# A change to a kernel

A Trainium2 kernel in raw Bass. Each change is traced through the code before it is run; then its result is given, and at the end why.

## The inputs

From the reference program:

~~~python
kernel_name = 'mk_conv_preact_d2_conv_nchw512_361ed1'
~~~

The reference program's inputs, by name, type and shape:

~~~text
x: float32 [8, 512, 32, 32]
L0_conv_Wqkv: float32 [512, 1536]
L0_conv_bqkv: float32 [1536]
L0_conv_Wout: float32 [512, 512]
L0_conv_bout: float32 [512]
L1_conv_ln_w: float32 [512]
L1_conv_ln_b: float32 [512]
L1_conv_wq: float32 [8, 64, 64]
L1_conv_wk: float32 [8, 64, 64]
L1_conv_wv: float32 [8, 64, 64]
L1_conv_w_out: float32 [512, 512]
L1_conv_b_out: float32 [512]
L1_conv_off_dw_w: float32 [64, 1, 6, 6]
L1_conv_off_dw_b: float32 [64]
L1_conv_off_pw_w: float32 [2, 64]
L1_conv_cpb_w1: float32 [128, 2]
L1_conv_cpb_b1: float32 [128]
L1_conv_cpb_w2: float32 [128, 128]
L1_conv_cpb_b2: float32 [128]
L1_conv_cpb_w3: float32 [1, 128]
L1_conv_cpb_b3: float32 [1]
~~~

## The kernel

This version passes the check below. Parts that the changes do not touch are left out, as marked.

~~~python
from contextlib import ExitStack
import concourse.bass as bass
from concourse import mybir
ALU = mybir.AluOpType
ACT = mybir.ActivationFunctionType
F32 = mybir.dt.float32
F32R = mybir.dt.float32r
BF16 = mybir.dt.bfloat16
AX = mybir.AxisListType
P = 128
B, C, HW = 8, 512, 1024
CT = C // P
HEADS, D = 8, 64
PAIRS = HEADS // 2
KT = HW // P
TILES = HEADS * KT
GROUP_TILES = 8
WIN = 16
PX = 64
PTS = 4
PXT = HW // P
GN_EPS, LN_EPS = 1e-5, 1e-6
UNITS = WIN * PTS // 2
ROWS = 7
SEG = WIN * PTS * C // 4
QSTEP, KSTEP = 4, 5
def ring_uses():
    names = [("v", n) for n in range(4)] + [("q", 0), ("k", 0), ("s", 0), ("s", 1)]
    for m in range(TILES):
        if m + 2 < TILES:
            names.append(("s", m + 2))
        if m // 16 + 1 < PAIRS and m % 16 == QSTEP:
            names.append(("q", m // 16 + 1))
        if m // 16 + 1 < PAIRS and m % 16 == KSTEP:
            names.append(("k", m // 16 + 1))
    names += [("o0", n) for n in range(CT)]
    names += [("tp", n) for n in range(4)] + [("tc", n) for n in range(CT)] + [("lq", n) for n in range(CT)]
    names += [("kv", 0), ("kvp", 0), ("sim", 0)]
    names += [("h2", n) for n in range(UNITS)] + [("bt", 0)]
    names += [("at", n) for n in range(CT)] + [("av", n) for n in range(CT)] + [("o1", n) for n in range(CT)]
    return {name: n for n, name in enumerate(names)}
USE = ring_uses()
assert len(USE) % 2 == 0
RING_PER = len(USE) // 2
DVE_STEPS = 39
def build(nc, x, wqkv, bqk, bv, wo0, bo0, lnw, lnb, wqT, wkT, wvT, woT, bo1, dww, dwb, pwT,
          w1T, b1, w2T, b2, w3c, b3, c_ident, c_gavg, c_gxy, c_grid, out):
    with ExitStack() as ctx:
        def sb(name, shape, dt=F32):
            return ctx.enter_context(nc.sbuf_tensor(name, shape, dt))
        def sem(name):
            return ctx.enter_context(nc.semaphore(name))
        W = sb("w_qkv", [P, CT, 3 * C])
        WO0 = sb("w_out0", [P, CT, C])
        WO1 = sb("w_out1", [P, CT, C])
        WQB = sb("wq_blocks", [P, CT, P])
        WKB = sb("wk_blocks", [P, CT, P])
        WVB = sb("wv_blocks", [P, CT, P])
        BQK = sb("b_qk", [P, 8])
        VB = sb("b_v", [P, C])
        BO0 = sb("b_out0", [P, CT])
        BO1 = sb("b_out1", [P, CT])
        LNW = sb("ln_w", [P, C])
        LNB = sb("ln_b", [P, C])
        CW = sb("conv_w", [P, 36])
        CB = sb("conv_b", [P, 1])
        PWZ = sb("off_pw", [P, 4])
# ... lines 68 to 77 left out
        IDENT = sb("ident", [P, P])
        GAVG = sb("group_average", [P, P])
        GXY = sb("point_grid", [64, 16])
        GRID = sb("pixel_grid", [64, 16])
        NEGHALF = sb("neg_half", [P, 8])
        ONES = sb("ones", [P, SEG * 4 // P], BF16)
        X = sb("x_image", [P, CT, HW])
        QK = sb("qk_stacks", [P, 2, 3, 2, HW], F32R)
        arena = sb("arena", [P, 19456])
        V = arena[:, 0:4096].rearrange("p (t c) -> p t c", c=C)
        PB = arena[:, 4096:7168].rearrange("p (n k) -> p n k", n=3)
        PT = arena[:, 7168:15360].rearrange("p (h t q) -> p h t q", h=2, t=KT)
        OT = arena[:, 15360:19456].rearrange("p (t q) -> p t q", t=CT)
        A = arena[:, 0:4096].rearrange("p (t q) -> p t q", t=CT)
        XP = arena[:, 4096:8192].rearrange("p (t c) -> p t c", t=PXT)
        OL = arena[:, 4096:8192].rearrange("p (t q) -> p t q", t=CT)
        Q1 = arena[:, 8192:12288].rearrange("p (t q) -> p t q", t=CT)
        AZ = arena[:, 8192:12288]
        RR = arena[:, 12288:16384].bitcast(BF16)
        PROD = arena[:, 12288:15488].rearrange("p (n e) -> p n e", n=2)
        YS = arena[:, 12288:14336].rearrange("p (n q) -> p n q", n=2)
        H2 = arena[:, 16384:19456].rearrange("p (n q) -> p n q", n=3)
        E = arena[0:64, 16384:17920].bitcast(BF16).rearrange("p (b c) -> p b c", b=6)
        LNI = arena[0:64, 18432:18688].rearrange("p (a b) -> p a b", a=2)
        LNO = arena[0:64, 18688:18944].rearrange("p (a b) -> p a b", a=2)
        HAT = arena[0:64, 18944:19072].rearrange("p (a b) -> p a b", b=8)
        BSR = arena[:, 16384:16896]
        BS = arena[:, 16896:17152].rearrange("p (b t e) -> p b t e", b=PXT, t=CT)
        XR = PB
        H1H = QK[:, 0, 0]
        H1L = QK[:, 0, 1]
        PAUSE = sb("pause_dve", [P, 1])
        POOL_PAUSE = sb("pause_pool", [P, 1])
        PW = sb("pixel_weights", [P, C])
        BNS = sb("bn_stats", [P, CT, 2, 6])
        GST = sb("channel_stats", [P, CT, 2])
        GSS = sb("group_stats", [P, CT, 2])
        SQ = sb("mean_squares", [P, CT])
        GVE = sb("group_var", [P, CT])
        GRS = sb("group_rstd", [P, CT])
        LVE = sb("ln_var", [P, PXT])
        LRS = sb("ln_rstd", [P, PXT])
        LNS = sb("ln_bn", [P, PXT, 6])
        LMV = sb("ln_mean_var", [P, PXT, 2])
        NM = sb("neg_max", [P, TILES])
        SS = sb("exp_sums", [P, TILES])
        RC = sb("recips", [P, GROUP_TILES])
        RT = sb("recips_T", [GROUP_TILES, P])
        RB = sb("recips_b", [P, 512])
        T4 = sb("conv_sums", [P, 256])
        TG = sb("conv_gelu", [P, CT, 64])
        OFF = sb("offsets", [64, 16])
        VXY = sb("vgrid", [64, 16])
        IXY = sb("sample_xy", [64, 16])
        WT = sb("pixel_weights_T", [P, PXT, CT, 16])
        KV = sb("sampled", [P, CT, 64])
        KZ = sb("k_blocks", [P, CT, WIN, 8])
        VZ = sb("v_blocks", [P, CT, P])
        FP = sb("log_parts", [64, 3, P], BF16)
        FR = sb("log_rest", [64, P])
        SM = sb("sim", [P, PXT * CT, 8])
        SMX = sb("sim_max", [P, 64])
        SMS = sb("sim_sum", [P, 64])
        BIG = ctx.enter_context(nc.psum_tensor("big", [P, 2, HW], F32))
        TB = ctx.enter_context(nc.psum_tensor("turned", [P, 2, 512], F32))
        OB = ctx.enter_context(nc.psum_tensor("out_acc", [P, 512], F32))
        MB = ctx.enter_context(nc.psum_tensor("misc", [P, 512], F32))
        rows_dram = nc.dram_tensor("mlp_rows", [ROWS, WIN * PTS * C], BF16).ap()
        w1_dram = nc.dram_tensor("mlp_w1_dram", [3, ROWS, P], BF16).ap()
        zeroed = sem("zeroed")
# ... lines 148 to 153 left out
        free = [sem("ring_free0"), sem("ring_free1")]
# ... lines 155 to 160 left out
        q_hi = sem("q_hi")
        k_hi = sem("k_hi")
        dup = sem("dup")
        mx = sem("mx")
        t_full = [sem("turned_full0"), sem("turned_full1")]
        t_free = [sem("turned_free0"), sem("turned_free1")]
        av_full = sem("av_full")
        ot_done = sem("ot_done")
        rc_done = sem("rc_done")
        rc_turned = sem("rc_turned")
        rt_done = sem("rt_done")
        rb_full = sem("rb_full")
        rb_done = sem("rb_done")
# ... lines 174 to 199 left out
        y_out = [sem("y_out0"), sem("y_out1")]
        dve_step = sem("dve_step")
        pool_step = sem("pool_step")
        def slot(name):
            return BIG[:, USE[name] % 2]
        def wait_full(eng, name, i):
            eng.wait_ge(full[USE[name] % 2], i * RING_PER + USE[name] // 2 + 1)
        def wait_free(eng, name, i):
            eng.wait_ge(free[USE[name] % 2], i * RING_PER + USE[name] // 2 + 1)
        def wait_emptied(eng, name, i):
            eng.wait_ge(free[USE[name] % 2], i * RING_PER + USE[name] // 2 + 2)
        def filled(ins, name):
            ins.then_inc(full[USE[name] % 2], 1)
        def freed(ins, name):
            ins.then_inc(free[USE[name] % 2], 1)
        def az_window(w):
            at = AZ[w * 64:(w + 1) * 64, w * 4:w * 4 + 1]
            return bass.AP(at.tensor, at.offset, [[at.ap[0][0], 64], [C + 8, PXT], [64, 8], [1, 4]])
        block = ctx.enter_context(nc.Block())
        @block.sync
        def _(sp):
# ... lines 221 to 231 left out
            for dst, src in loads:
                sp.dma_start(dst, src).then_inc(w_in, 16)
            sp.wait_ge(zeroed, 1)
            padded = [(W3Z[:, 31:32], w3c)]
            for h in range(2):
# ... lines 237 to 240 left out
            for dst, src in padded:
                sp.dma_start(dst, src).then_inc(w_in, 16)
            assert len(loads) + len(padded) == N_LOADS
            sp.wait_ge(w1_split, 1)
            for j in range(3):
                sp.dma_start(w1_dram[:, 2 * j:2 * j + 2].rearrange("i c m -> c i m"),
                             WB1P[0:2]).then_inc(w1_out, 16)
            sp.dma_start(w1_dram[:, 6:7].rearrange("i c m -> c i m"), WB1P[2:3]).then_inc(w1_out, 16)
            sp.dma_start(rows_dram[6].rearrange("(p n) -> p n", p=P), ONES[:]).then_inc(w1_out, 16)
            sp.wait_ge(w1_out, 16 * 5)
            for s in range(4):
                sp.dma_start(W1R[32 * s:32 * s + 3 * ROWS], w1_dram.rearrange("i b m -> (i b) m")).then_inc(w1_in, 16)
            with sp.Fori(0, B) as i:
                xi = x[i].rearrange("(t p) n -> p t n", p=P)
                yi = out[i].rearrange("(t p) n -> p t n", p=P)
                assert USE[("o1", CT - 1)] == len(USE) - 1
                sp.wait_ge(free[1], i * RING_PER + 1)
                sp.dma_start(X[:], xi).then_inc(x_in, 16)
                for p in range(PAIRS):
                    wait_emptied(sp, ("k", p), i)
                    for part in (1, 2):
                        for h in range(2):
                            own, other = slice(64 * h, 64 * h + 64), slice(64 - 64 * h, 128 - 64 * h)
                            sp.dma_start(QK[other, p % 2, part, h].bitcast(F32),
                                         QK[own, p % 2, part, h].bitcast(F32)).then_inc(dup, 16)
                sp.wait_ge(t_full[1], i * TILES + TILES + 3)
                for t in range(CT):
                    if t >= 2:
                        wait_emptied(sp, ("o0", t - 2), i)
                    sp.dma_start(XR[:, t % 2], xi[:, t]).then_inc(xr_in[t % 2], 16)
                sp.wait_ge(e_done, i + 1)
                sp.dma_start(rows_dram[0:6].rearrange("b (p n) -> p b n", p=64), E).then_inc(rows_out, 16)
                sp.wait_ge(rows_out, i * 16 + 16)
                for s in range(4):
                    for d in range(3):
                        sp.dma_start(RR[32 * s + ROWS * d:32 * s + ROWS * d + ROWS],
                                     rows_dram[:, SEG * s:SEG * (s + 1)]).then_inc(rows_in, 16)
                for t in range(CT):
                    wait_emptied(sp, ("o1", t), i)
                    sp.dma_start(yi[:, t], YS[:, t % 2]).then_inc(y_out[t % 2], 16)
            for s in range(2):
                sp.wait_ge(y_out[s], 16 * B * CT // 2 + 16)
        @block.gpsimd
        def _(pool):
            pool.memset(NEGHALF[:], -0.5).then_inc(pool_step, 1)
            pool.wait_ge(pool_step, 1)
            with pool.Fori(0, B) as i:
                def rstd(dst, src, n, ready, done, k):
                    pool.wait_ge(ready, k)
                    pool.tensor_tensor(dst, src, NEGHALF[:, 0:n], ALU.pow).then_inc(done, 1)
                rstd(GRS[:], GVE[:], CT, gn_var, gn_rstd, i * 2 + 1)
                rstd(GRS[:], GVE[:], CT, gn_var, gn_rstd, i * 2 + 2)
# ... lines 293 to 297 left out
        def _(pe):
            def project(name, i, weights, n0, moving):
                wait_free(pe, name, i)
                for n in range(2):
                    for k in range(CT):
                        mm = pe.matmul(slot(name)[:, 512 * n:512 * n + 512], weights[:, k, n0:n0 + P],
                                       moving[:, k, 512 * n:512 * n + 512], start=(k == 0), stop=(k == CT - 1))
                filled(mm, name)
            def scores(m, i):
                p, hf, h, j = m // 16, m // 8 % 2, m // 4 % 2, m % 4
                wait_free(pe, ("s", m), i)
                if m % 16 == 0:
                    pe.wait_ge(dup, (i * PAIRS + p + 1) * 64)
                q0 = 512 * hf + 128 * j
                for n in range(2):
                    for part in (1, 2):
                        mm = pe.matmul(slot(("s", m))[:, 512 * n:512 * n + 512], QK[:, p % 2, 0, h, q0:q0 + P],
                                       QK[:, p % 2, part, h, 512 * n:512 * n + 512],
                                       start=(part == 1), stop=(part == 2))
                filled(mm, ("s", m))
            def turn(m, i):
                wait_emptied(pe, ("s", m), i)
                for half in range(2):
                    pe.wait_ge(t_free[half], i * TILES + m + 1)
                    for k in range(4):
                        kt = 4 * half + k
                        mm = pe.transpose(TB[:, half, k * P:(k + 1) * P], PB[:, m % 3, kt * P:(kt + 1) * P], IDENT[:])
                    mm.then_inc(t_full[half], 1)
            def value_product(g, i):
                p = g // 2
                pe.wait_ge(t_free[0], i * TILES + 8 * g + 9)
                pe.wait_ge(t_free[1], i * TILES + 8 * g + 9)
                pe.wait_ge(ot_done, i * 8 + g + 1)
                for kt in range(KT):
                    for h in range(2):
                        hc = (2 * p + h) * D
                        mm = pe.matmul(OB[D * h:D * h + D, :], V[:, kt, hc:hc + D], PT[:, h, kt],
                                       start=(kt == 0), stop=(kt == KT - 1))
                mm.then_inc(av_full, 1)
                pe.wait_ge(rc_done, i * 8 + g + 1)
                pe.transpose(MB[0:8, 0:P], RC[:], IDENT[:]).then_inc(rc_turned, 1)
            def spread_recips(g, i):
                pe.wait_ge(rt_done, i * 8 + g + 1)
                for j in range(4):
                    for h in range(2):
                        row = 4 * h + j
                        mm = pe.matmul(MB[D * h:D * h + D, P * j:P * (j + 1)],
                                       IDENT[0:8, row:row + 1].broadcast_to([8, D]), RT[:],
                                       start=(j == 0), stop=True, skip_group_check=True)
                mm.then_inc(rb_full, 1)
# ... lines 348 to 350 left out
            with pe.Fori(0, B) as i:
# ... lines 352 to 365 left out
                scores(0, i)
                scores(1, i)
                for m in range(TILES):
                    turn(m, i)
                    if m + 2 < TILES:
                        scores(m + 2, i)
                    nxt = m // 16 + 1
                    if nxt < PAIRS and m % 16 == QSTEP:
                        project(("q", nxt), i, W, P * nxt, X)
                    if nxt < PAIRS and m % 16 == KSTEP:
                        project(("k", nxt), i, W, C + P * nxt, X)
                    if m % 8 == 0 and m:
                        value_product(m // 8 - 1, i)
                    if m % 8 == 1 and m > 1:
                        spread_recips(m // 8 - 1, i)
                value_product(7, i)
                spread_recips(7, i)
                pe.wait_ge(ot_done, i * 8 + 9)
# ... lines 384 to 443 left out
                def mlp1(u):
                    if u:
                        pe.wait_ge(h1_done, i * UNITS + u)
                    for w in range(2):
                        row = 2 * u + w
                        s, o = row // 16, row % 16 * 512
                        rows = slice(32 * s, 32 * s + 3 * ROWS)
                        mm = pe.matmul(TB[:, w], W1R[rows], RR[rows, o:o + 512], start=True, stop=True)
                    mm.then_inc(h1_full, 1)
                def mlp2(u):
                    wait_free(pe, ("h2", u), i)
                    pe.wait_ge(h1_done, i * UNITS + u + 1)
                    ops = ((W2H, H1H), (W2H, H1L), (W2L, H1H))
                    for n, (w, h) in enumerate(ops):
                        for c in range(2):
                            mm = pe.matmul(slot(("h2", u))[:, 512 * c:512 * c + 512], w[:],
                                           h[:, u % 2, 512 * c:512 * c + 512], start=(n == 0), stop=(n == 2))
                    filled(mm, ("h2", u))
                def mlp3(v):
                    wait_emptied(pe, ("h2", 2 * v), i)
                    wait_emptied(pe, ("h2", 2 * v + 1), i)
                    for j in range(4):
                        mm = pe.matmul(OB[32 * j:32 * j + 32, :], W3Z[:, 31 - v:63 - v],
                                       H2[:, (2 * v + j // 2) % 3, 512 * (j % 2):512 * (j % 2) + 512],
                                       start=(v == 0), stop=(v == WIN - 1), skip_group_check=True)
                    mm.then_inc(l3_done, 1)
# ... lines 470 to 502 left out
        def _(act):
            with act.Fori(0, B) as i:
                def high(name, part, first, p, done):
                    wait_full(act, (name, p), i)
                    for h in range(2):
                        rows = slice(64 * h, 64 * h + 64)
                        a = act.activation(QK[rows, p % 2, part, h], slot((name, p))[rows], ACT.Identity,
                                           bias=BQK[rows, first + p:first + p + 1])
                    a.then_inc(done, 1)
                def exp(m):
                    act.wait_ge(mx, i * TILES + m + 1)
                    act.wait_ge(t_full[1], i * TILES + m + 1)
                    freed(act.activation(PB[:, m % 3], slot(("s", m)), ACT.Exp, bias=NM[:, m:m + 1],
                                         accum_out=SS[:, m:m + 1]), ("s", m))
                def copy_turned(m):
                    act.wait_ge(t_full[0], i * TILES + m + 1)
                    if m % 8 == 0 and m:
                        act.wait_ge(av_full, i * 8 + m // 8)
                    h, j = m // 4 % 2, m % 4
                    act.activation(PT[:, h, 0:4, P * j:P * j + P], TB[:, 0].rearrange("p (k q) -> p k q", k=4),
                                   ACT.Copy).then_inc(t_free[0], 1)
                def copy_recips(g):
                    act.wait_ge(rc_turned, i * 8 + g + 1)
                    act.activation(RT[:], MB[0:8, 0:P], ACT.Copy).then_inc(rt_done, 1)
                def copy_spread(g):
                    act.wait_ge(rb_full, i * 8 + g + 1)
                    act.activation(RB[:], MB[:], ACT.Copy).then_inc(rb_done, 1)
                high("q", 0, 0, 0, q_hi)
                high("k", 1, 4, 0, k_hi)
                for m in range(-1, TILES):
                    if m + 1 < TILES:
                        exp(m + 1)
                    if m >= 0:
                        copy_turned(m)
                        nxt = m // 16 + 1
                        if nxt < PAIRS and m % 16 == QSTEP:
                            high("q", 0, 0, nxt, q_hi)
                        if nxt < PAIRS and m % 16 == KSTEP:
                            high("k", 1, 4, nxt, k_hi)
                        if m % 8 == 0 and m:
                            copy_recips(m // 8 - 1)
                        if m % 8 == 1 and m > 1:
                            copy_spread(m // 8 - 1)
                copy_recips(7)
                copy_spread(7)
# ... lines 548 to 560 left out
                act.wait_ge(off_full, i + 1)
                act.activation(OFF[:], MB[0:64, 0:16], ACT.Tanh).then_inc(off_done, 1)
                act.wait_ge(log_in, i + 1)
                act.activation(LNO.rearrange("p a b -> p (a b)"), LNI.rearrange("p a b -> p (a b)"),
                               ACT.Ln, bias=1.0).then_inc(log_out, 1)
                def relu1(u):
                    act.wait_ge(h1_full, i * UNITS + u + 1)
                    if u >= 2:
                        wait_full(act, ("h2", u - 2), i)
                    act.activation(H1H[:, u % 2], TB[:].rearrange("p s n -> p (s n)"), ACT.Relu).then_inc(h1_hi, 1)
                relu1(0)
                for u in range(UNITS):
# ... lines 573 to 579 left out
                act.wait_ge(l3_done, i * WIN + WIN)
                act.activation(BSR, OB[:], ACT.Identity, bias=B3[:, 0:1]).then_inc(bsr_done, 1)
                act.wait_ge(sm_in, i + 1)
                act.activation(SM[:].rearrange("p a b -> p (a b)"), SM[:].rearrange("p a b -> p (a b)"),
                               ACT.Exp).then_inc(sm_exp, 1)
                for t in (0, 2):
                    wait_full(act, ("at", t), i)
# ... lines 587 to 593 left out
        def _(dve):
# ... lines 595 to 597 left out
            for s in (free[0], free[1], t_free[0], t_free[1], ot_done):
                dve.sem_inc(s, 1)
            dve.sem_inc(t_full[1], 3)
# ... lines 601 to 604 left out
            def setup(ins):
                steps[0] += 1
                ins.then_inc(dve_step, 1)
                dve.wait_ge(dve_step, steps[0])
# ... lines 609 to 615 left out
            setup(dve.tensor_copy(W2H[:], W2[:]))
            dve.tensor_tensor(W2L[:], W2[:], W2H[:].bitcast(F32), ALU.subtract).then_inc(w_ready, 1)
            first = steps[0]
            with dve.Fori(0, B) as i:
                n_steps = [0]
                def link(ins):
                    n_steps[0] += 1
                    ins.then_inc(dve_step, 1)
                    dve.wait_ge(dve_step, i * DVE_STEPS + first + n_steps[0])
                def group_stats(k):
                    for t in range(CT):
                        for s in range(2):
                            ins = dve.bn_stats(BNS[:, t, s], X[:, t, 512 * s:512 * s + 512])
                    link(ins)
                    dve.memset(PAUSE[:], 0.0)
                    for t in range(CT):
                        ins = dve.bn_aggr(GST[:, t], BNS[:, t].rearrange("p s e -> p (s e)"))
                    link(ins)
                    link(dve.tensor_tensor(SQ[:], GST[:, :, 0], GST[:, :, 0], ALU.mult))
                    dve.tensor_tensor(GST[:, :, 1], GST[:, :, 1], SQ[:], ALU.add).then_inc(gn_in, 1)
                    dve.wait_ge(gn_sum, i * 2 + k + 1)
                    link(dve.tensor_copy(GSS[:].rearrange("p t s -> p (t s)"), MB[:, 0:8]))
                    link(dve.tensor_tensor(SQ[:], GSS[:, :, 0], GSS[:, :, 0], ALU.mult))
                    link(dve.tensor_tensor(GVE[:], GSS[:, :, 1], SQ[:], ALU.subtract))
                    dve.tensor_scalar(GVE[:], GVE[:], 0.0, GN_EPS, ALU.max, ALU.add).then_inc(gn_var, 1)
                    dve.wait_ge(gn_rstd, i * 2 + k + 1)
                def low(name, part, first_b, p, hi):
                    dve.wait_ge(hi, i * PAIRS + p + 1)
                    wait_full(dve, (name, p), i)
                    for h in range(2):
                        own, other = slice(64 * h, 64 * h + 64), slice(64 - 64 * h, 128 - 64 * h)
                        dst = QK[other, p % 2, 0, h] if name == "q" else QK[own, p % 2, 2, h]
                        ins = dve.scalar_tensor_tensor(out=dst, in0=slot((name, p))[own],
                                                       scalar=BQK[own, first_b + p:first_b + p + 1],
                                                       in1=QK[own, p % 2, part, h].bitcast(F32),
                                                       op0=ALU.add, op1=ALU.subtract)
                    freed(ins, (name, p))
                def row_max(m):
                    wait_full(dve, ("s", m), i)
                    dve.tensor_reduce(NM[:, m:m + 1], slot(("s", m)), AX.X, ALU.max, negate=True).then_inc(mx, 1)
                def copy_turned(m):
                    dve.wait_ge(t_full[1], i * TILES + m + 4)
                    if m % 8 == 0 and m:
                        dve.wait_ge(av_full, i * 8 + m // 8)
                    h, j = m // 4 % 2, m % 4
                    dve.tensor_copy(PT[:, h, 4:8, P * j:P * j + P], TB[:, 1].rearrange("p (k q) -> p k q", k=4))\
                        .then_inc(t_free[1], 1)
                def recips(g):
                    for m in (8 * g + 6, 8 * g + 7):
                        wait_emptied(dve, ("s", m), i)
                    dve.reciprocal(RC[:], SS[:, 8 * g:8 * g + 8]).then_inc(rc_done, 1)
                def outputs(g):
                    dve.wait_ge(rb_done, i * 8 + g + 1)
                    dve.wait_ge(av_full, i * 8 + g + 1)
                    dve.tensor_tensor(OT[:, g // 2, 512 * (g % 2):512 * (g % 2) + 512], OB[:], RB[:], ALU.mult)\
                        .then_inc(ot_done, 1)
# ... lines 672 to 681 left out
                low("k", 1, 4, 0, k_hi)
                for m in range(-1, TILES):
                    if m + 1 < TILES:
                        row_max(m + 1)
                    if m >= 0:
                        if m % 8 == 0 and m:
                            recips(m // 8 - 1)
                        copy_turned(m)
                        nxt = m // 16 + 1
                        if nxt < PAIRS and m % 16 == QSTEP + 1:
                            low("q", 0, 0, nxt, q_hi)
                        if nxt < PAIRS and m % 16 == KSTEP + 1:
                            low("k", 1, 4, nxt, k_hi)
                        if m % 8 == 2 and m > 2:
                            outputs(m // 8 - 1)
                recips(7)
                outputs(7)
# ... lines 699 to 719 left out
                link(ins)
                dve.tensor_scalar(LVE[:], LMV[:, :, 1], LN_EPS, None, ALU.add).then_inc(ln_var, 1)
                dve.wait_ge(ln_rstd, i + 1)
                for r in range(PXT):
# ... lines 724 to 732 left out
                for s in range(2):
                    dve.wait_ge(y_out[s], i * 32 + 16)
                for n in range(4):
                    oy, ox = n // 2, n % 2
# ... lines 737 to 806 left out
                def low1(u):
                    dve.wait_ge(h1_hi, i * UNITS + u + 1)
                    dve.scalar_tensor_tensor(out=H1L[:, u % 2], in0=TB[:].rearrange("p s n -> p (s n)"), scalar=0.0,
                                             in1=H1H[:, u % 2].bitcast(F32), op0=ALU.max, op1=ALU.subtract)\
                        .then_inc(h1_done, 1)
# ... lines 812 to 855 left out
N_LOADS = 22 + 9
def windowed(ap):
    return ap.rearrange("p (a b y x) -> p a y b x", a=4, b=4, y=8)
def raster(ap):
    return ap.rearrange("p (a y b x) -> p a y b x", a=4, y=8, b=4)
def kernel(**inputs):
# ... lines 862 to 865 left out
    def tiles(a):
        return np.ascontiguousarray(a.reshape(-1, P).T)
    part = np.arange(P)
    group = (part[:, None] // 16 == part[None, :] // 16).astype(np.float32) / 16
    pt = np.arange(64) % PTS
    gxy = np.tile(np.stack([pt % 2, pt // 2], 1), (1, 8)).astype(np.float32)
# ... lines 872 to 904 left out
    args = {n: nc.dram_tensor(f"in_{n}", a.shape, F32, kind="ExternalInput").ap() for n, a in arrays.items()}
    args["out"] = nc.dram_tensor("out", (B, C, HW), F32, kind="ExternalOutput").ap()
# ... lines 907 to 910 left out
~~~

## The check

Each version is built for the chip and then run in the instruction-level simulator with its race detector on. The run must end, and the outputs must be finite and agree with the reference within bounds. A version can fail by a data race, a semaphore race, a deadlock, NaN or inf, wrong values, a read of memory that it has not written, or a refusal by the build. The simulator fills memory that was never written with NaN and refuses most reads of bytes that still belong to an earlier tile. The race detector takes semaphore waits and drains, with what follows from them, as order. Queue order serves between TensorE's matmuls and transposes, except in the row-tile case below; on another engine it does not order a compute instruction's write after an earlier compute instruction's read, whatever the distance. It also counts as data races, when nothing orders them, two engines on one PSUM bank and 32-partition quadrant, reads included; two matmuls from different row tiles of one tiling mode into one bank and quadrant; and two Pool instructions in which different Q7 cores both read or both write the same 16 partitions, the cores being counted from each operand's start partition. A wait on an engine's compute instruction covers its earlier compute instructions. Most reads of SBUF or PSUM bytes last written under another tensor's name are refused, padding included.

## Change 1, to the kernel above

~~~diff
--- before.py
+++ after.py
@@ -14,7 +14,6 @@
 PAIRS = HEADS // 2
 KT = HW // P
 TILES = HEADS * KT
-GROUP_TILES = 8
 WIN = 16
 PX = 64
 PTS = 4
@@ -23,16 +22,13 @@
 UNITS = WIN * PTS // 2
 ROWS = 7
 SEG = WIN * PTS * C // 4
-QSTEP, KSTEP = 4, 5
+STEPS = PAIRS * KT
+PIECES = 4
+def piece_of(n):
+    p, j = n // KT + 1, n % KT
+    return (p, j // 2, j % 2) if p < PAIRS else None
 def ring_uses():
-    names = [("v", n) for n in range(4)] + [("q", 0), ("k", 0), ("s", 0), ("s", 1)]
-    for m in range(TILES):
-        if m + 2 < TILES:
-            names.append(("s", m + 2))
-        if m // 16 + 1 < PAIRS and m % 16 == QSTEP:
-            names.append(("q", m // 16 + 1))
-        if m // 16 + 1 < PAIRS and m % 16 == KSTEP:
-            names.append(("k", m // 16 + 1))
+    names = [("v", n) for n in range(4)] + [("q", 0), ("k", 0)] + [("s", m) for m in range(TILES)]
     names += [("o0", n) for n in range(CT)]
     names += [("tp", n) for n in range(4)] + [("tc", n) for n in range(CT)] + [("lq", n) for n in range(CT)]
     names += [("kv", 0), ("kvp", 0), ("sim", 0)]
@@ -82,12 +78,12 @@
         NEGHALF = sb("neg_half", [P, 8])
         ONES = sb("ones", [P, SEG * 4 // P], BF16)
         X = sb("x_image", [P, CT, HW])
-        QK = sb("qk_stacks", [P, 2, 3, 2, HW], F32R)
-        arena = sb("arena", [P, 19456])
+        QK = sb("qk_halves", [P, 2, 4, HW], F32R)
+        arena = sb("arena", [P, 20480])
         V = arena[:, 0:4096].rearrange("p (t c) -> p t c", c=C)
-        PB = arena[:, 4096:7168].rearrange("p (n k) -> p n k", n=3)
-        PT = arena[:, 7168:15360].rearrange("p (h t q) -> p h t q", h=2, t=KT)
-        OT = arena[:, 15360:19456].rearrange("p (t q) -> p t q", t=CT)
+        PB = arena[:, 4096:8192].rearrange("p (n k) -> p n k", n=4)
+        PT = arena[:, 8192:16384].rearrange("p (b h t q) -> p b h t q", b=2, h=2, t=KT)
+        OT = arena[:, 16384:20480].rearrange("p (t q) -> p t q", t=CT)
         A = arena[:, 0:4096].rearrange("p (t q) -> p t q", t=CT)
         XP = arena[:, 4096:8192].rearrange("p (t c) -> p t c", t=PXT)
         OL = arena[:, 4096:8192].rearrange("p (t q) -> p t q", t=CT)
@@ -104,8 +100,8 @@
         BSR = arena[:, 16384:16896]
         BS = arena[:, 16896:17152].rearrange("p (b t e) -> p b t e", b=PXT, t=CT)
         XR = PB
-        H1H = QK[:, 0, 0]
-        H1L = QK[:, 0, 1]
+        H1H = QK[:, 0, 0:2]
+        H1L = QK[:, 0, 2:4]
         PAUSE = sb("pause_dve", [P, 1])
         POOL_PAUSE = sb("pause_pool", [P, 1])
         PW = sb("pixel_weights", [P, C])
@@ -121,9 +117,8 @@
         LMV = sb("ln_mean_var", [P, PXT, 2])
         NM = sb("neg_max", [P, TILES])
         SS = sb("exp_sums", [P, TILES])
-        RC = sb("recips", [P, GROUP_TILES])
-        RT = sb("recips_T", [GROUP_TILES, P])
-        RB = sb("recips_b", [P, 512])
+        RC = sb("recips", [P, 2, 4])
+        RB = sb("recips_b", [P, 2, 256])
         T4 = sb("conv_sums", [P, 256])
         TG = sb("conv_gelu", [P, CT, 64])
         OFF = sb("offsets", [64, 16])
@@ -144,6 +139,7 @@
         MB = ctx.enter_context(nc.psum_tensor("misc", [P, 512], F32))
         rows_dram = nc.dram_tensor("mlp_rows", [ROWS, WIN * PTS * C], BF16).ap()
         w1_dram = nc.dram_tensor("mlp_w1_dram", [3, ROWS, P], BF16).ap()
+        rc_dram = nc.dram_tensor("recips_dram", [2, 4, P], F32).ap()
         zeroed = sem("zeroed")
         w_in = sem("w_in")
         w1_out = sem("w1_out")
@@ -160,17 +156,17 @@
         xn = sem("xn")
         q_hi = sem("q_hi")
         k_hi = sem("k_hi")
-        dup = sem("dup")
         mx = sem("mx")
-        t_full = [sem("turned_full0"), sem("turned_full1")]
+        t_full = sem("turned_full")
         t_free = [sem("turned_free0"), sem("turned_free1")]
+        piece_full = sem("piece_full")
+        piece_hi = sem("piece_hi")
+        piece_free = sem("piece_free")
         av_full = sem("av_full")
         ot_done = sem("ot_done")
         rc_done = sem("rc_done")
-        rc_turned = sem("rc_turned")
-        rt_done = sem("rt_done")
-        rb_full = sem("rb_full")
-        rb_done = sem("rb_done")
+        rc_out = [sem("rc_out0"), sem("rc_out1")]
+        rb_in = [sem("rb_in0"), sem("rb_in1")]
         xr_in = [sem("xr_in0"), sem("xr_in1")]
         gnorm = sem("gnorm")
         ln_var = sem("ln_var")
@@ -256,14 +252,19 @@
                 assert USE[("o1", CT - 1)] == len(USE) - 1
                 sp.wait_ge(free[1], i * RING_PER + 1)
                 sp.dma_start(X[:], xi).then_inc(x_in, 16)
-                for p in range(PAIRS):
-                    wait_emptied(sp, ("k", p), i)
-                    for part in (1, 2):
-                        for h in range(2):
-                            own, other = slice(64 * h, 64 * h + 64), slice(64 - 64 * h, 128 - 64 * h)
-                            sp.dma_start(QK[other, p % 2, part, h].bitcast(F32),
-                                         QK[own, p % 2, part, h].bitcast(F32)).then_inc(dup, 16)
-                sp.wait_ge(t_full[1], i * TILES + TILES + 3)
+                for u in range(STEPS // 2):
+                    b, k = u % 2, u // 2
+                    sp.wait_ge(rc_done, i * 16 + u + 1)
+                    sp.dma_start(rc_dram[b].rearrange("m q -> q m"), RC[:, b], allow_slow_non_contiguous=True)\
+                        .then_inc(rc_out[b], 16)
+                    sp.wait_ge(rc_out[b], i * 128 + 16 * k + 16)
+                    if u >= 2:
+                        sp.wait_ge(ot_done, i * 16 + u - 1)
+                    for h in range(2):
+                        sp.dma_start(RB[D * h:D * h + D, b],
+                                     rc_dram[b, 2 * h:2 * h + 2].rearrange("m q -> (m q)").partition_broadcast(D))\
+                            .then_inc(rb_in[b], 16)
+                sp.wait_ge(t_full, i * TILES + TILES)
                 for t in range(CT):
                     if t >= 2:
                         wait_emptied(sp, ("o0", t - 2), i)
@@ -303,48 +304,55 @@
                         mm = pe.matmul(slot(name)[:, 512 * n:512 * n + 512], weights[:, k, n0:n0 + P],
                                        moving[:, k, 512 * n:512 * n + 512], start=(k == 0), stop=(k == CT - 1))
                 filled(mm, name)
-            def scores(m, i):
-                p, hf, h, j = m // 16, m // 8 % 2, m // 4 % 2, m % 4
-                wait_free(pe, ("s", m), i)
-                if m % 16 == 0:
-                    pe.wait_ge(dup, (i * PAIRS + p + 1) * 64)
-                q0 = 512 * hf + 128 * j
-                for n in range(2):
-                    for part in (1, 2):
-                        mm = pe.matmul(slot(("s", m))[:, 512 * n:512 * n + 512], QK[:, p % 2, 0, h, q0:q0 + P],
-                                       QK[:, p % 2, part, h, 512 * n:512 * n + 512],
-                                       start=(part == 1), stop=(part == 2))
-                filled(mm, ("s", m))
-            def turn(m, i):
-                wait_emptied(pe, ("s", m), i)
-                for half in range(2):
-                    pe.wait_ge(t_free[half], i * TILES + m + 1)
-                    for k in range(4):
-                        kt = 4 * half + k
-                        mm = pe.transpose(TB[:, half, k * P:(k + 1) * P], PB[:, m % 3, kt * P:(kt + 1) * P], IDENT[:])
-                    mm.then_inc(t_full[half], 1)
-            def value_product(g, i):
-                p = g // 2
-                pe.wait_ge(t_free[0], i * TILES + 8 * g + 9)
-                pe.wait_ge(t_free[1], i * TILES + 8 * g + 9)
-                pe.wait_ge(ot_done, i * 8 + g + 1)
+            def scores(n, i):
+                p, j = n // KT, n % KT
+                for h in range(2):
+                    wait_free(pe, ("s", 2 * n + h), i)
+                if j == 0 and p:
+                    pe.wait_ge(piece_free, (i * 3 + p) * PIECES + 1)
+                for c in range(2):
+                    for a, b in ((0, 2), (0, 3), (1, 2)):
+                        for h in range(2):
+                            rows = slice(D * h, D * h + D)
+                            mm = pe.matmul(slot(("s", 2 * n + h))[:, 512 * c:512 * c + 512],
+                                           QK[rows, p % 2, a, P * j:P * j + P],
+                                           QK[rows, p % 2, b, 512 * c:512 * c + 512],
+                                           start=(b == 2 and a == 0), stop=(a == 1))
+                            if c == 1 and a == 1:
+                                filled(mm, ("s", 2 * n + h))
+            def turn(n, h, i):
+                wait_emptied(pe, ("s", 2 * n + h), i)
+                if h:
+                    pe.wait_ge(t_free[0], i * STEPS + n + 1)
+                else:
+                    pe.wait_ge(t_free[1], i * STEPS + n + 1)
                 for kt in range(KT):
+                    mm = pe.transpose(TB[:, kt // 4, kt % 4 * P:kt % 4 * P + P],
+                                      PB[:, 2 * h + n % 2, kt * P:(kt + 1) * P], IDENT[:])
+                mm.then_inc(t_full, 1)
+            def value_product(u, half, i):
+                p = u // 4
+                if half == 0:
+                    pe.wait_ge(t_free[0], i * STEPS + 2 * u + 2)
+                    pe.wait_ge(t_free[1], i * STEPS + 2 * u + 3)
+                    pe.wait_ge(ot_done, i * 16 + u + 1)
+                for kt in range(4 * half, 4 * half + 4):
                     for h in range(2):
                         hc = (2 * p + h) * D
-                        mm = pe.matmul(OB[D * h:D * h + D, :], V[:, kt, hc:hc + D], PT[:, h, kt],
+                        mm = pe.matmul(OB[D * h:D * h + D, 0:256], V[:, kt, hc:hc + D], PT[:, u % 2, h, kt],
                                        start=(kt == 0), stop=(kt == KT - 1))
-                mm.then_inc(av_full, 1)
-                pe.wait_ge(rc_done, i * 8 + g + 1)
-                pe.transpose(MB[0:8, 0:P], RC[:], IDENT[:]).then_inc(rc_turned, 1)
-            def spread_recips(g, i):
-                pe.wait_ge(rt_done, i * 8 + g + 1)
-                for j in range(4):
-                    for h in range(2):
-                        row = 4 * h + j
-                        mm = pe.matmul(MB[D * h:D * h + D, P * j:P * (j + 1)],
-                                       IDENT[0:8, row:row + 1].broadcast_to([8, D]), RT[:],
-                                       start=(j == 0), stop=True, skip_group_check=True)
-                mm.then_inc(rb_full, 1)
+                if half == 1:
+                    mm.then_inc(av_full, 1)
+            def piece(n, i):
+                p, which, half = piece_of(n)
+                weights, c = (0, C)[which // 2], 512 * (which % 2)
+                if half == 0:
+                    pe.wait_ge(piece_free, (i * 3 + p - 1) * PIECES + which + 1)
+                for k in (2 * half, 2 * half + 1):
+                    mm = pe.matmul(MB[:], W[:, k, weights + P * p:weights + P * p + P], X[:, k, c:c + 512],
+                                   start=(k == 0), stop=(k == CT - 1))
+                if half == 1:
+                    mm.then_inc(piece_full, 1)
             pe.wait_ge(w_in, 16 * N_LOADS)
             pe.wait_ge(w_ready, 1)
             pe.wait_ge(w1_in, 64)
@@ -363,24 +371,22 @@
                     filled(mm, ("v", n))
                 project(("q", 0), i, W, 0, X)
                 project(("k", 0), i, W, C, X)
+                wait_emptied(pe, ("q", 0), i)
+                wait_emptied(pe, ("k", 0), i)
                 scores(0, i)
-                scores(1, i)
-                for m in range(TILES):
-                    turn(m, i)
-                    if m + 2 < TILES:
-                        scores(m + 2, i)
-                    nxt = m // 16 + 1
-                    if nxt < PAIRS and m % 16 == QSTEP:
-                        project(("q", nxt), i, W, P * nxt, X)
-                    if nxt < PAIRS and m % 16 == KSTEP:
-                        project(("k", nxt), i, W, C + P * nxt, X)
-                    if m % 8 == 0 and m:
-                        value_product(m // 8 - 1, i)
-                    if m % 8 == 1 and m > 1:
-                        spread_recips(m // 8 - 1, i)
-                value_product(7, i)
-                spread_recips(7, i)
-                pe.wait_ge(ot_done, i * 8 + 9)
+                piece(0, i)
+                for n in range(STEPS):
+                    if n + 1 < STEPS:
+                        scores(n + 1, i)
+                    turn(n, 0, i)
+                    if n >= 2:
+                        value_product(n // 2 - 1, n % 2, i)
+                    turn(n, 1, i)
+                    if piece_of(n + 1):
+                        piece(n + 1, i)
+                for half in range(2):
+                    value_product(STEPS // 2 - 1, half, i)
+                pe.wait_ge(ot_done, i * 16 + 17)
                 for t in range(CT):
                     project(("o0", t), i, WO0, P * t, OT)
                 pe.wait_ge(gn_in, i * 2 + 2)
@@ -504,47 +510,41 @@
             with act.Fori(0, B) as i:
                 def high(name, part, first, p, done):
                     wait_full(act, (name, p), i)
-                    for h in range(2):
-                        rows = slice(64 * h, 64 * h + 64)
-                        a = act.activation(QK[rows, p % 2, part, h], slot((name, p))[rows], ACT.Identity,
-                                           bias=BQK[rows, first + p:first + p + 1])
-                    a.then_inc(done, 1)
-                def exp(m):
+                    act.activation(QK[:, p % 2, part], slot((name, p)), ACT.Identity,
+                                   bias=BQK[:, first + p:first + p + 1]).then_inc(done, 1)
+                def high_piece(n):
+                    p, which, _ = piece_of(n)
+                    c, first = 512 * (which % 2), 4 * (which // 2)
+                    act.wait_ge(piece_full, (i * 3 + p - 1) * PIECES + which + 1)
+                    act.activation(QK[:, p % 2, 2 * (which // 2), c:c + 512], MB[:], ACT.Identity,
+                                   bias=BQK[:, first + p:first + p + 1]).then_inc(piece_hi, 1)
+                def exp(n, h):
+                    m = 2 * n + h
                     act.wait_ge(mx, i * TILES + m + 1)
-                    act.wait_ge(t_full[1], i * TILES + m + 1)
-                    freed(act.activation(PB[:, m % 3], slot(("s", m)), ACT.Exp, bias=NM[:, m:m + 1],
+                    if n >= 2:
+                        act.wait_ge(t_full, i * TILES + m - 3)
+                    freed(act.activation(PB[:, 2 * h + n % 2], slot(("s", m)), ACT.Exp, bias=NM[:, m:m + 1],
                                          accum_out=SS[:, m:m + 1]), ("s", m))
-                def copy_turned(m):
-                    act.wait_ge(t_full[0], i * TILES + m + 1)
-                    if m % 8 == 0 and m:
-                        act.wait_ge(av_full, i * 8 + m // 8)
-                    h, j = m // 4 % 2, m % 4
-                    act.activation(PT[:, h, 0:4, P * j:P * j + P], TB[:, 0].rearrange("p (k q) -> p k q", k=4),
-                                   ACT.Copy).then_inc(t_free[0], 1)
-                def copy_recips(g):
-                    act.wait_ge(rc_turned, i * 8 + g + 1)
-                    act.activation(RT[:], MB[0:8, 0:P], ACT.Copy).then_inc(rt_done, 1)
-                def copy_spread(g):
-                    act.wait_ge(rb_full, i * 8 + g + 1)
-                    act.activation(RB[:], MB[:], ACT.Copy).then_inc(rb_done, 1)
+                def copy_turned(n):
+                    act.wait_ge(t_full, i * TILES + 2 * n + 1)
+                    if n % 2 == 0 and n >= 4:
+                        act.wait_ge(av_full, i * 16 + n // 2 - 1)
+                    j = n % 2
+                    act.activation(PT[:, n // 2 % 2, 0, :, P * j:P * j + P],
+                                   TB[:].rearrange("p s (k q) -> p (s k) q", k=4), ACT.Copy).then_inc(t_free[0], 1)
                 high("q", 0, 0, 0, q_hi)
-                high("k", 1, 4, 0, k_hi)
-                for m in range(-1, TILES):
-                    if m + 1 < TILES:
-                        exp(m + 1)
-                    if m >= 0:
-                        copy_turned(m)
-                        nxt = m // 16 + 1
-                        if nxt < PAIRS and m % 16 == QSTEP:
-                            high("q", 0, 0, nxt, q_hi)
-                        if nxt < PAIRS and m % 16 == KSTEP:
-                            high("k", 1, 4, nxt, k_hi)
-                        if m % 8 == 0 and m:
-                            copy_recips(m // 8 - 1)
-                        if m % 8 == 1 and m > 1:
-                            copy_spread(m // 8 - 1)
-                copy_recips(7)
-                copy_spread(7)
+                high("k", 2, 4, 0, k_hi)
+                for h in range(2):
+                    exp(0, h)
+                for s in range(2):
+                    act.wait_ge(y_out[s], i * 32 + 16)
+                for n in range(STEPS):
+                    copy_turned(n)
+                    if n + 1 < STEPS:
+                        for h in range(2):
+                            exp(n + 1, h)
+                    if piece_of(n + 1) and n % 2 == 0:
+                        high_piece(n + 1)
                 for n in range(4):
                     wait_full(act, ("tp", n), i)
                     freed(act.activation(XP[:, 2 * n:2 * n + 2].rearrange("p b c -> p (b c)"), slot(("tp", n)),
@@ -595,9 +595,8 @@
             for t in (WQB, WKB, WVB, PWZ, W3Z, WT, KZ, VZ, PW):
                 dve.memset(t[:], 0.0)
             dve.memset(ONES[:], 1.0).then_inc(zeroed, 1)
-            for s in (free[0], free[1], t_free[0], t_free[1], ot_done):
+            for s in (free[0], free[1], t_free[1], piece_free, ot_done):
                 dve.sem_inc(s, 1)
-            dve.sem_inc(t_full[1], 3)
             for s in (y_out[0], y_out[1]):
                 dve.sem_inc(s, 16)
             dve.wait_ge(w_in, 16 * N_LOADS)
@@ -640,35 +639,42 @@
                     dve.tensor_scalar(GVE[:], GVE[:], 0.0, GN_EPS, ALU.max, ALU.add).then_inc(gn_var, 1)
                     dve.wait_ge(gn_rstd, i * 2 + k + 1)
                 def low(name, part, first_b, p, hi):
-                    dve.wait_ge(hi, i * PAIRS + p + 1)
+                    dve.wait_ge(hi, i + 1)
                     wait_full(dve, (name, p), i)
-                    for h in range(2):
-                        own, other = slice(64 * h, 64 * h + 64), slice(64 - 64 * h, 128 - 64 * h)
-                        dst = QK[other, p % 2, 0, h] if name == "q" else QK[own, p % 2, 2, h]
-                        ins = dve.scalar_tensor_tensor(out=dst, in0=slot((name, p))[own],
-                                                       scalar=BQK[own, first_b + p:first_b + p + 1],
-                                                       in1=QK[own, p % 2, part, h].bitcast(F32),
-                                                       op0=ALU.add, op1=ALU.subtract)
-                    freed(ins, (name, p))
+                    freed(dve.scalar_tensor_tensor(out=QK[:, p % 2, part + 1], in0=slot((name, p)),
+                                                   scalar=BQK[:, first_b + p:first_b + p + 1],
+                                                   in1=QK[:, p % 2, part].bitcast(F32),
+                                                   op0=ALU.add, op1=ALU.subtract), (name, p))
+                def low_piece(n):
+                    p, which, _ = piece_of(n)
+                    c, first_b, part = 512 * (which % 2), 4 * (which // 2), 2 * (which // 2)
+                    dve.wait_ge(piece_hi, (i * 3 + p - 1) * PIECES + which + 1)
+                    dve.scalar_tensor_tensor(out=QK[:, p % 2, part + 1, c:c + 512], in0=MB[:],
+                                             scalar=BQK[:, first_b + p:first_b + p + 1],
+                                             in1=QK[:, p % 2, part, c:c + 512].bitcast(F32),
+                                             op0=ALU.add, op1=ALU.subtract).then_inc(piece_free, 1)
                 def row_max(m):
                     wait_full(dve, ("s", m), i)
                     dve.tensor_reduce(NM[:, m:m + 1], slot(("s", m)), AX.X, ALU.max, negate=True).then_inc(mx, 1)
-                def copy_turned(m):
-                    dve.wait_ge(t_full[1], i * TILES + m + 4)
-                    if m % 8 == 0 and m:
-                        dve.wait_ge(av_full, i * 8 + m // 8)
-                    h, j = m // 4 % 2, m % 4
-                    dve.tensor_copy(PT[:, h, 4:8, P * j:P * j + P], TB[:, 1].rearrange("p (k q) -> p k q", k=4))\
-                        .then_inc(t_free[1], 1)
-                def recips(g):
-                    for m in (8 * g + 6, 8 * g + 7):
-                        wait_emptied(dve, ("s", m), i)
-                    dve.reciprocal(RC[:], SS[:, 8 * g:8 * g + 8]).then_inc(rc_done, 1)
-                def outputs(g):
-                    dve.wait_ge(rb_done, i * 8 + g + 1)
-                    dve.wait_ge(av_full, i * 8 + g + 1)
-                    dve.tensor_tensor(OT[:, g // 2, 512 * (g % 2):512 * (g % 2) + 512], OB[:], RB[:], ALU.mult)\
-                        .then_inc(ot_done, 1)
+                def copy_turned(n):
+                    dve.wait_ge(t_full, i * TILES + 2 * n + 2)
+                    if n % 2 == 0 and n >= 4:
+                        dve.wait_ge(av_full, i * 16 + n // 2 - 1)
+                    j = n % 2
+                    dve.tensor_copy(PT[:, n // 2 % 2, 1, :, P * j:P * j + P],
+                                    TB[:].rearrange("p s (k q) -> p (s k) q", k=4)).then_inc(t_free[1], 1)
+                def recips(u):
+                    for h in range(2):
+                        wait_emptied(dve, ("s", 4 * u + 2 + h), i)
+                    if u >= 2:
+                        dve.wait_ge(rc_out[u % 2], i * 128 + 16 * (u // 2))
+                    dve.reciprocal(RC[:, u % 2].rearrange("p (h j) -> p h j", h=2),
+                                   SS[:, 4 * u:4 * u + 4].rearrange("p (j h) -> p h j", h=2)).then_inc(rc_done, 1)
+                def outputs(u):
+                    dve.wait_ge(rb_in[u % 2], i * 256 + 32 * (u // 2) + 32)
+                    dve.wait_ge(av_full, i * 16 + u + 1)
+                    dve.tensor_tensor(OT[:, u // 4, 256 * (u % 4):256 * (u % 4) + 256], OB[:, 0:256], RB[:, u % 2],
+                                      ALU.mult).then_inc(ot_done, 1)
                 dve.wait_ge(x_in, i * 16 + 16)
                 group_stats(0)
                 for t in range(CT):
@@ -679,23 +685,21 @@
                     freed(dve.tensor_tensor(V[:, 2 * n:2 * n + 2], slot(("v", n)).rearrange("p (s c) -> p s c", s=2),
                                             VB[:].unsqueeze(1).broadcast_to([P, 2, C]), ALU.add), ("v", n))
                 low("q", 0, 0, 0, q_hi)
-                low("k", 1, 4, 0, k_hi)
-                for m in range(-1, TILES):
-                    if m + 1 < TILES:
-                        row_max(m + 1)
-                    if m >= 0:
-                        if m % 8 == 0 and m:
-                            recips(m // 8 - 1)
-                        copy_turned(m)
-                        nxt = m // 16 + 1
-                        if nxt < PAIRS and m % 16 == QSTEP + 1:
-                            low("q", 0, 0, nxt, q_hi)
-                        if nxt < PAIRS and m % 16 == KSTEP + 1:
-                            low("k", 1, 4, nxt, k_hi)
-                        if m % 8 == 2 and m > 2:
-                            outputs(m // 8 - 1)
-                recips(7)
-                outputs(7)
+                low("k", 2, 4, 0, k_hi)
+                for h in range(2):
+                    row_max(h)
+                for n in range(STEPS):
+                    if n + 1 < STEPS:
+                        for h in range(2):
+                            row_max(2 * n + 2 + h)
+                    if n % 2:
+                        recips(n // 2)
+                        if n >= 3:
+                            outputs(n // 2 - 1)
+                    copy_turned(n)
+                    if piece_of(n + 1) and n % 2 == 0:
+                        low_piece(n + 1)
+                outputs(STEPS // 2 - 1)
                 for t in range(CT):
                     wait_full(dve, ("o0", t), i)
                     dve.wait_ge(xr_in[t % 2], i * 32 + 16 * (t // 2) + 16)
~~~

### Trace

1. Hunks in order.
- Constants: `STEPS`=32, `PIECES`=4, `piece_of`; the ring loses q/k for p≥1 (72→70 first-phase names, even).
- `QK` becomes [P,2,4,HW]; arena 20480; `PB` 4 slots, `PT` double-buffered, `OT` at 16384:20480; `H1H`/`H1L` re-sliced.
- `RC` [P,2,4], `RB` [P,2,256], `rc_dram`; `RT` gone.
- Semaphores: single `t_full`; new `piece_full/hi/free`, `rc_out`, `rb_in`; `dup`, `rc_turned`, `rt_done`, `rb_full`, `rb_done` gone.
- Sync: dup DMAs replaced by an RC→DRAM→RB round trip.
- TensorE: `scores` on row halves, `turn` fills both TB banks, `value_product` in halves into `OB[:,0:256]`, `piece` into `MB`; new loop.
- ScalarE: `high_piece`, `exp`, `copy_turned` (head 0); new loop.
- VectorE: presets, `low_piece`, `copy_turned` (head 1), `recips`, `outputs`; new loop.

2. Ring count. Before: 4+2+64+6=76 names; after: 4+2+64=70. The "72" in step 1 is wrong; 70 is right, still even. ("s",m) has index 6+m, so its slot is m%2=h.

3. Row tiles in `scores`. Do the two row tiles share a bank? h=0 (rows 0:64) writes `BIG[:,0]`, h=1 (rows 64:128) writes `BIG[:,1]`; each slot is 1024 fp32, two banks of its own. A slot always gets the same row tile, and reuse passes `wait_free`. No shared bank.

4. TB. `turn(n,0)` waits `t_free[1] >= n+1`; preset 1 plus VectorE copies 0..n-1 gives n+1. `turn(n,1)` waits `t_free[0] >= n+1`, no preset, so ScalarE copy n is done. ScalarE's copy waits `t_full >= 2n+1` (turn(n,0)), VectorE's waits 2n+2 (turn(n,1)). The four accesses are chained, so no two engines meet in TB.

5. PB and PT. `exp(n,h)` overwrites slot `2h+n%2`, last read by turn(n-2,h), whose `t_full` count is 2(n-2)+h+1 = m-3. It matches `t_full >= m - 3`. `value_product(u,0)` waits `t_free[0] >= 2u+2` and `t_free[1] >= 2u+3`: copies 2u and 2u+1 on both engines. PT buffer u%2 is rewritten at n=2u+4 after `av_full >= n//2-1` = u+1. These counts agree.

6. Pieces. `piece_of(n)`: p=n//8+1, which=(n%8)//2, half=n%2. TensorE `piece(n)` increments `piece_full` only `if half == 1`, i.e. for odd n: piece(1) gives 1, piece(3) gives 2. TensorE issues piece(0) before the loop and `piece(n+1)` at the end of iteration n. ScalarE calls `high_piece(n+1)` when `n % 2 == 0`, so n+1 is odd: at n=0, high_piece(1) waits `piece_full >= 1`, supplied by piece(1) at the end of TensorE iteration 0. `piece_free`: preset 1; piece(2) (which=1) waits 2, i.e. low_piece(1). `scores(8)` waits 4+1=5, the four low pieces of p=1. Counts hold, 12 per image.

7. Does the schedule progress? Image 0.
- TensorE: scores(0), piece(0), then n=0: scores(1) waits `wait_free` of s2, s3, i.e. exp(0,0), exp(0,1), which precede ScalarE's loop. turn(0,0), then turn(0,1) after ScalarE copy 0, then piece(1).
- ScalarE n=0: copy 0, exp(1,·) need `mx` 3,4 from VectorE n=0 `row_max(2)`, `row_max(3)`, available after scores(1). high_piece(1) needs piece(1).
- VectorE n=0: copy 0, low_piece(1).
- n=1: TensorE scores(2) needs exp(1,·), done; turn(1,0), turn(1,1) needs ScalarE copy 1; piece(2). VectorE: row_max(4,5), recips(0) waits s2, s3 emptied, done; copy 1.
- n=2: TensorE value_product(0,0): `ot_done >= 1` preset. n=3: value_product(0,1) gives `av_full`=1 before turn(3,1). VectorE n=3: recips(1), outputs(0) waits `rb_in[0] >= 32` and `av_full >= 1`, then copy 3. Sync u=0 needs only `rc_done >= 1`.
- n=4: value_product(1,0) waits `ot_done >= 2` (outputs(0)) and `t_free[1] >= 5` (copy 3). ScalarE copy 4 waits `av_full >= 1`.
- Last: n=31 VectorE recips(15), outputs(14), copy 31; TensorE value_product(15), `ot_done >= 16`; outputs(15) gives 17. No cycle.

8. RB reuse. Sync u≥2 waits `ot_done >= u-1` before overwriting `RB[:, u%2]`. The previous reader is outputs(u-2). `ot_done` has preset 1 (`for s in (free[0], free[1], t_free[1], piece_free, ot_done)`), so after outputs(j) it is j+2; outputs(u-2) is done at value u. TensorE's `ot_done >= u+1` for outputs(u-1) and the final 17 confirm this offset. The wait `u - 1` covers only outputs(u-3). For u=2: wait `ot_done >= 1`, met by the preset alone.

9. Does another wait cover it? Sync u=2 waits `rc_done >= 3`, recips(2), issued by VectorE at n=5. outputs(0) precedes recips(2) on VectorE, and a wait on an engine's compute instruction covers its earlier compute instructions. In general outputs(u-2) is issued at n=2u-1 and recips(u) at n=2u+1. The line `sp.wait_ge(rc_done, i * 16 + u + 1)` closes the suspicion of step 8. It also orders u=0,1 of later images.

10. RC and `rc_dram`. recips(u) waits `rc_out[b] >= 16*(u//2)`: the store of u-2 finished. `rc_dram[b]` rewrite at u follows the RB loads of u-2: outputs(u-2) waited for `rb_in[b] >= 32*((u-2)//2)+32`, and step 9 orders it. Two DMAs share `rb_in[b]`, waited on only at full 32; the next pair follows outputs(u-2). Layout: `SS` index 4u+2j+h → RC (h j); RB rows 64h.. hold [j0 128 | j1 128], matching PT's `P*j` columns.

11. MB. piece(0) writes MB; the earlier reader is the `GSS` copy in `group_stats(0)`, which precedes `low` on VectorE, and TensorE waits `wait_emptied(pe, ("k", 0), i)`. ScalarE read, VectorE read and next write are chained by `piece_full`, `piece_hi`, `piece_free`. QK[p%2] overwritten by high_piece for p+1: its last readers, scores of p-1, precede the piece matmul that raises `piece_full`.

12. Aliases. PT still covers `YS` (12288:14336), now in buffer 1. ScalarE waits `y_out[s] >= i*32+16`; VectorE's copy follows turn(n,1), which follows ScalarE copy n, so it is ordered too. XR loads wait `t_full >= 64`, all turns. OT still overlaps H2/BSR, now shifted, and Q1/AZ/RR lie under PT; the later-phase waits are left out.

13. Legality. OB halves use quadrants 0-1 and 2-3 with separate starts; the group stays open across transposes into TB banks only. `low` inputs still start on equal partitions. SBUF: QK shrinks 16 KiB, arena grows 4 KiB. The RC store puts partitions on dim 0 with 4-byte runs, 512 descriptors; `allow_slow_non_contiguous` and `partition_broadcast` are builder features on which the Trainium skill does not say.

14. Weighing. No cycle and no unordered pair follows from the printed lines. The riskiest new access is the DMA overwrite of `RB[:, b]`, whose `ot_done` wait is one short; `sp.wait_ge(rc_done, i * 16 + u + 1)` closes it. Residual risk lies in the builder's treatment of the new DMA patterns and in omitted later-phase lines. The forecast is a pass.

Verdict before the run: it passes the check (chance of passing: 62 in 100).

### Result

The version passed the check. It also gave the right result on a Trainium2 chip.

## Why change 1 passed

A near version deadlocked:

~~~text
DeadlockException: Deadlock detected!
simulate(): machine quiescent with 33 timeline(s) still parked — deadlock:
  core 0 I-143: parked on SemWait { wait: SyncWait { sync_type: semaphore, id: 127, ant_name: Some("rc_done"), wait_mode: sem_ge_reg, wait_value: None, wait_reg: Some("SP_tmp_140") }, receive_overhead_ns: 0 }
  core 0 I-3072: parked on SemWait { wait: SyncWait { sync_type: semaphore, id: 119, ant_name: Some("turned_full"), wait_mode: sem_ge_reg, wait_value: None, wait_reg: Some("Activation_tmp_3061") }, receive_overhead_ns: 8 }
[cut]
~~~

From that version to this one:

~~~diff
--- before.py
+++ after.py
@@ -375,4 +375,5 @@
                 wait_emptied(pe, ("k", 0), i)
                 scores(0, i)
+                piece(0, i)
                 for n in range(STEPS):
                     if n + 1 < STEPS:
@@ -382,6 +383,6 @@
                         value_product(n // 2 - 1, n % 2, i)
                     turn(n, 1, i)
-                    if piece_of(n):
-                        piece(n, i)
+                    if piece_of(n + 1):
+                        piece(n + 1, i)
                 for half in range(2):
                     value_product(STEPS // 2 - 1, half, i)
@@ -543,6 +544,6 @@
                         for h in range(2):
                             exp(n + 1, h)
-                    if piece_of(n) and n % 2:
-                        high_piece(n)
+                    if piece_of(n + 1) and n % 2 == 0:
+                        high_piece(n + 1)
                 for n in range(4):
                     wait_full(act, ("tp", n), i)
@@ -697,6 +698,6 @@
                             outputs(n // 2 - 1)
                     copy_turned(n)
-                    if piece_of(n) and n % 2:
-                        low_piece(n)
+                    if piece_of(n + 1) and n % 2 == 0:
+                        low_piece(n + 1)
                 outputs(STEPS // 2 - 1)
                 for t in range(CT):
~~~

The tightest place is the hand-over to a new head pair. `scores(8)` waits `piece_free >= (i * 3 + p) * PIECES + 1`, which is 5: the preset 1 plus the four `low_piece` calls of p=1. TensorE issues `scores(n + 1, i)` at the top of iteration n, so piece(7) must be issued before iteration 7. `piece(n + 1, i)` issues it at the end of iteration 6, and `piece(0, i)` before the loop supplies the first half of the first group.

The near version issued `piece(n, i)` at the end of iteration n. There `scores(8)` blocks at the top of iteration 7 with `piece_free` at 4. low_piece(7) needs high_piece(7), which needs piece(7), which stands behind `scores(8)` in TensorE's own program. The rule comes from the code: a wait cannot be met by work that its own engine issues later.

The message fits, though TensorE's line is cut. ScalarE is parked on `turned_full`, likely `copy_turned(7)` waiting for 15 with 14 reached, since turn(7,0) follows `scores(8)`. Sync is parked on `rc_done`, likely u=3 waiting for 4, since VectorE's `row_max(16)` blocks ahead of recips(3).

Here high_piece(7) and low_piece(7) run at n=6 and need nothing from iteration 7.

The trace in hindsight. Step 6 came nearest: it placed piece(n+1) at the end of iteration n and counted `scores(8)` at 5. It did not state that piece(7) precedes `scores(8)`, and step 7 ran n=0 to 4 and 31, skipping n=6 and 7, so "No cycle" was not tested at the tightest point. Step 1 is false in "72→70 first-phase names": the count was 76→70, as step 2 correctly recounted. Step 11 has the wrong index in "QK[p%2] overwritten by high_piece for p+1": that call writes `QK[:, (p+1) % 2]`, the half that scores of p-1 last read, so the ordering it gives holds. Step 13 is false in "across transposes into TB banks only": between its two halves the OB group also stays open across `piece` matmuls into MB and `scores` matmuls into BIG, which are other banks too. Step 12 rested on left-out later-phase waits, step 13 on unknown builder behaviour. The pass, with a right result on the chip, settles that the DMA patterns build and that the aliases raise no race in the check.

To carry over. When projection work for the next pair is spread through a pipelined loop that issues scores one step ahead, run the trips at the pair boundary by hand and check that the last piece is issued on TensorE before the `scores` that waits for it.
